# A change to a kernel

A Trainium2 kernel in raw Bass. Each change is traced through the code before it is run; then its result is given, and at the end why.

## The inputs

The reference program's inputs, by name, type and shape:

~~~text
x: float32 [32, 112, 320]
ctx_2048: float32 [32, 375, 512]
fside_S_0: float32 [112]
L0_xattn_Wq: float32 [320, 320]
L0_xattn_Wk: float32 [320, 512]
L0_xattn_Wv: float32 [320, 512]
L0_xattn_Wk_ip: float32 [320, 512]
L0_xattn_Wv_ip: float32 [320, 512]
L0_xattn_Wo: float32 [320, 320]
L0_xattn_bo: float32 [320]
L1_xattn_W_q: float32 [320, 320]
L1_xattn_W_k: float32 [512, 320]
L1_xattn_W_v: float32 [512, 320]
L1_xattn_W_k_ip: float32 [512, 320]
L1_xattn_W_v_ip: float32 [512, 320]
L1_xattn_W_out: float32 [320, 320]
L1_xattn_b_out: float32 [320]
~~~

## The kernel

This version passes the check below. Parts that the changes do not touch are left out, as marked.

~~~python
from contextlib import ExitStack
import concourse.bass as bass
from concourse import mybir
from concourse.alu_op_type import AluOpType as ALU
B, S, C, T, E = 32, 112, 320, 375, 512
H, D = 20, 16
TEXT0, TEXT1, NIP = 77, 371, 4
KW = 384
GH, NG = 4, 5
QW = GH * S
FV0, FV1 = D + 1, D + 1 + NIP
ROWS = [128, 128, 115]
PV_PARTS = [((0, 1), (2,), (3, 4)), ((0, 1, 2, 3), (4,))]
PV_SETS = ((0, 1, 2), (3, 4))
SETS_FROM = 2
EPS2 = 1e-24
QROWS = [(0, 3), (3 * D, 2), (5 * D, 1)]
KPART = [0, 0, 0, 1, 1, 2]
HALVES = [(0, 12), (12, 20)]
MT = [(0, 0), (128, 0), (192, 64)]
NI = B * NIP
GO = [0, T - NIP, T - NIP + 243]
TEXT_TILE = 3
QUAD = 4
KST_FIRST = [2, 0, 3, 1, 4, 5, 0, 1]
NT, NIT = QUAD * TEXT0, T - TEXT0
class Order:
    def __init__(self):
        self.stages, self.nth, self.many = [], {}, {}
        self.ring, self.slot, self.freed = {}, {}, {}
    def add(self, kind, *key):
        self.many[kind] = self.many.get(kind, 0) + 1
        self.nth[kind, key] = self.many[kind]
        self.stages.append((kind, key))
    def at(self, kind, *key):
        return self.nth[kind, key]
    def share(self, buffer, slots, what, signal, value):
        ends = self.ring.setdefault(buffer, [])
        self.slot[buffer, what] = len(ends) % slots
        self.freed[buffer, what] = ends[len(ends) - slots] if len(ends) >= slots else None
        ends.append((signal, value))
    def borrow(self, buffer, slots, what):
        ends = self.ring.get(buffer, [])
        self.slot[buffer, what] = len(ends) % slots
        self.freed[buffer, what] = ends[len(ends) - slots] if len(ends) >= slots else None
def stage_order():
# ... lines 47 to 49 left out
    def in_bank(what, signal, value):
        o.share("R", 3, what, signal, value)
    def flush():
        now = later[:]
        later.clear()
        for stage in now:
            o.add(*stage)
    def warm(bank, n):
        key = (o.many.get("warm", 0), bank, n)
        o.add("warm", *key)
        if bank == "R":
            o.borrow("R", 3, ("warm",) + key)
    def keys(b, l, m):
        o.add("k", b, l, m)
        in_bank(("k", b, l, m), "k_rem", o.at("k", b, l, m))
        o.share("rem", 2, ("k", b, l, m), "k_low", o.at("k", b, l, m))
    def text_keys(n):
        first = n // QUAD * QUAD + QUAD
        if n % QUAD and first < B:
            keys(first, "t", n % QUAD - 1)
            if n % QUAD == 3 and first + QUAD < B:
                o.add("text_ctx", first + QUAD)
    def queries(b, l):
        o.add("q", b, l)
        in_bank(("q", b, l), "q_rem", o.at("q", b, l))
    def text_values(b):
        o.add("v_mm", b, 0, TEXT_TILE)
        in_bank(("v", b, 0, TEXT_TILE), "v_copied", o.at("v_mm", b, 0, TEXT_TILE))
        flush()
        o.add("v", b, 0, TEXT_TILE)
# ... lines 80 to 122 left out
    def maxima(b, l, between):
        for h in range(0, H, 5):
            for h0, wide in ((h, True), (h + 3, False)):
                o.add("s_max", b, l, h0, wide)
                if wide:
                    o.share("ST", 1, ("s_max", b, l, h0), "s_max_read", o.at("s_max", b, l, h0, wide))
                else:
                    for part in ("PV", "NS"):
                        o.share(part, 1, ("s_max", b, l, h0), "s_max_read", o.at("s_max", b, l, h0, wide))
                between()
        return m_rows(b, l)
    def m_rows(b, l):
        yield
        o.add("m_T", b, l)
        in_bank(("m_T", b, l), "m_hi", o.at("m_T", b, l))
        yield
        o.add("m_split", b, l)
    def scores(b, l, g):
        n = uses[0]
        uses[0] += 1
        o.add("scores", b, l, g, n)
        if l == 0:
            o.share("ST", 1, ("scores", n), "p_whole", n + 1)
        return n
# ... lines 147 to 160 left out
    def groups0(b, between):
        prev = None
        for g in range(NG + 1):
            n = scores(b, 0, g) if g < NG else None
            between(g)
            if g in (3, 5):
                turn(b, 0, g // 2 - 1)
            if g:
                o.add("pv0", b, g - 1, prev)
                o.share("PV", 1, ("pv", prev), "pv_read", prev + 1)
            prev = n
    def turn(b, l, part):
        o.add("pvT", b, l, part)
        in_bank(("pvT", b, l, part), "pvT_read", o.at("pvT", b, l, part))
# ... lines 175 to 210 left out
        yield
        o.add("x1_T", b)
        in_bank(("x1_T", b), "x1_T_copied", o.at("x1_T", b))
        yield
        queries(b, 1)
    def finish1(b):
        o.add("v_ip", b)
        o.add("ns_copy", b)
        yield
        o.add("ns_T", b)
        in_bank(("ns_T", b), "d_bound", b + 1)
        yield
        o.add("fuse", b)
        yield
        o.add("ip_softmax", b)
        yield
        o.add("ip_T", b)
        in_bank(("ip_T", b), "ip_T_copied", o.at("ip_T", b))
        yield
        o.add("ip_mm", b)
        in_bank(("ip_mm", b), "ip_added", o.at("ip_mm", b))
        yield
        o.add("o_T", b, 1)
        in_bank(("o_T", b, 1), "o_T_copied", o.at("o_T", b, 1))
        yield
        o.add("o_mm", b, 1)
        in_bank(("o_mm", b, 1), "x_added", o.at("o_mm", b, 1))
        o.add("out", b)
    def take(pieces, n):
        for _ in range(n):
            next(pieces, None)
# ... lines 242 to 291 left out
    def among():
        n = next(gaps)
        if n:
            warm("R", n)
# ... lines 296 to 302 left out
    for b in range(B + 1):
# ... lines 304 to 306 left out
        first, last = iter(()), iter(())
        def among0(g):
            take(rows1, 1)
            if not b and g == 2:
                o.add("k_stack", 1, 0, 0)
            if not b and g == 3:
                o.add("ctx", 2)
            take(pieces, 1 if b + 1 < B and (b or g < 4) else 0)
            if g < 2:
                flush()
        def among1(g, end):
            if g or not end:
                take(first, 1)
            if b + 1 == B and g == 0 and not end:
                warm("NS", 9)
            if g == 0 and b + 1 < B:
                take(pieces, 1)
            if end and g == 2 and b < B:
                o.add("k_stack", b, 1, 0)
# ... lines 326 to 359 left out
        if b + 1 < B:
            o.add("xn", b + 1)
        if b and b + 2 < B:
            o.add("ctx", b + 2)
        if not b:
            o.add("text_rest", 1)
        count = [0]
        rows0 = iter(())
        def between():
            count[0] += 1
            if count[0] > 9:
                take(rows0, 1)
            if count[0] in (1, 2, 3, 5, 7, 9, 10):
                take(last, 1)
            if count[0] in (2, 4, 6, 8, 11, 12, 14, 16):
                take(pieces, 1)
            if not b and count[0] > 9:
                warm("R", (4, 0, 2, 3, 2, 3, 3)[count[0] - 10])
            if b + 1 == B:
                warm("R", 2)
        if b + 1 < B:
            rows0 = maxima(b + 1, 0, between)
            take(rows0, 1)
        if b + 1 == B:
            take(pieces, 4)
        if b < B:
            rows1 = maxima(b, 1, between)
            take(rows1, 1)
        if b + 1 == B:
            take(rows1, 9)
        take(rows0, 9)
        for n in (17, 0, 0, 2, 5, 3, 0):
            take(last, 1)
            if n and b == B:
                warm("R", n)
        take(pieces, 99)
    return o
class Waiter:
    def __init__(self, engine):
        self.engine, self.passed = engine, {}
    def wait_ge(self, sem, value):
        if self.passed.get(sem.name, 0) < value:
            self.passed[sem.name] = value
            self.engine.wait_ge(sem, value)
class Steps:
    def __init__(self):
        self.n = 0
    def one(self):
        self.n += 1
        return 1
def xattn_two_layers(nc, a, out):
    fp32, f32r, bf16 = mybir.dt.float32, mybir.dt.float32r, mybir.dt.bfloat16
    ACT, X = mybir.ActivationFunctionType, mybir.AxisListType.X
    ctx = ExitStack()
    with ctx:
        def sb(name, shape, dt=fp32):
            return ctx.enter_context(nc.sbuf_tensor(name, shape, dt))
        def pb(name, shape, dt=fp32):
            return ctx.enter_context(nc.psum_tensor(name, shape, dt))
        def sem(name):
            return ctx.enter_context(nc.semaphore(name))
        kd = [nc.dram_tensor(f"k_split{l}", [B, 3, C, T], bf16, kind="Internal").ap() for l in range(2)]
        qd = [nc.dram_tensor(f"q_split{l}", [B, 3, C, S], bf16, kind="Internal").ap() for l in range(2)]
        vipd = nc.dram_tensor("v_ip", [B * NIP, C], fp32, kind="Internal").ap()
# ... lines 424 to 434 left out
        Qs = [sb(f"Qs{i}", [102, H, S], bf16) for i in range(2)]
# ... lines 436 to 466 left out
        m1 = sb("m1", [S, H])
        mrem = sb("mrem", [2 * H, S])
        ms = sb("ms", [2 * H, 3, S], bf16)
        sip = [sb(f"sip{i}", [S, H, NIP]) for i in range(2)]
        num = sb("num", [S, H, NIP])
        zs = sb("zs", [S, H])
        zq = sb("zq", [S, H])
        d2 = sb("d2", [S, H])
        fus = [sb(f"fus{i}", [S, H, NIP]) for i in range(2)]
        sm = [sb(f"sm{i}", [S, H]) for i in range(3)]
# ... lines 477 to 495 left out
        vipf = pvt_all[:, 0:C]
        ST = pb("ST", [128, 3, 512])
        PN = pb("PN", [128, 2, 512])
        PV, NS = PN[:, 0, :], PN[:, 1, :]
        R = [pb(f"R{i}", [128, 512]) for i in range(3)]
        k_mm, k_hi, k_rem, k_mid, k_mid_act, k_low, k_ready = (
            sem(n) for n in ("k_mm", "k_hi", "k_rem", "k_mid", "k_mid_act", "k_low", "k_ready"))
        q_mm, q_hi, q_rem, q_mid, q_low = (sem(n) for n in ("q_mm", "q_hi", "q_rem", "q_mid", "q_low"))
        v_mm, v_copied = (sem(n) for n in ("v_mm", "v_copied"))
        c_hi, c_low, c_image, wk_hi, wk_low, c_pads = (
            sem(n) for n in ("c_hi", "c_low", "c_image", "wk_hi", "wk_low", "c_pads"))
        g_mm, g_hi, g_lo, g4_scaled, w4_copied = (sem(n) for n in ("g_mm", "g_hi", "g_lo", "g4_scaled", "w4_copied"))
        s_max_mm, s_max_read, m_T, m_hi, m_low = (
            sem(n) for n in ("s_max_mm", "s_max_read", "m_T", "m_hi", "m_low"))
        s_mm, p_whole, p_round, w_made = (sem(n) for n in ("s_mm", "p_whole", "p_round", "w_made"))
        pv_mm, pv_read, pvT, pvT_read, o_added = (sem(n) for n in ("pv_mm", "pv_read", "pvT", "pvT_read", "o_added"))
        y_mm, w_times_y, ns_added, ns_mm, ns_read, ns_T = (
            sem(n) for n in ("y_mm", "w_times_y", "ns_added", "ns_mm", "ns_read", "ns_T"))
        d_bound, d_root, fused, fus_less, ip_exp, ip_weights, ip_T, ip_T_copied, ip_mm, ip_added, num_read = (
            sem(n) for n in ("d_bound", "d_root", "fused", "fus_less", "ip_exp", "ip_weights", "ip_T", "ip_T_copied",
                             "ip_mm", "ip_added", "num_read"))
        o_T, o_T_copied, o_mm, x_added, x1_T, x1_T_copied = (
            sem(n) for n in ("o_T", "o_T_copied", "o_mm", "x_added", "x1_T", "x1_T_copied"))
        kip_mm, kip_hi, kip_rem, kip_mid, kip_low = (sem(n) for n in ("kip_mm", "kip_hi", "kip_rem", "kip_mid", "kip_low"))
        vip_mm, vip_copied, nip_mm, nip_max, nip_root, csq_made, ones_set, vbd_made = (
            sem(n) for n in ("vip_mm", "vip_copied", "nip_mm", "nip_max", "nip_root", "csq_made", "ones_set", "vbd_made"))
        pads_set, pool_set, oT_ones, v_mask, wv_hi, wv_low = (
            sem(n) for n in ("pads_set", "pool_set", "oT_ones", "v_mask", "wv_hi", "wv_low"))
        act_step, dve_step, pool_step = (sem(n) for n in ("act_step", "dve_step", "pool_step"))
        freed_by = {"k_rem": k_rem, "k_low": k_low, "q_rem": q_rem, "v_copied": v_copied, "g_lo": g_lo,
                    "m_hi": m_hi, "w_times_y": w_times_y, "o_T_copied": o_T_copied, "x_added": x_added,
                    "x1_T_copied": x1_T_copied, "d_bound": d_bound, "ip_T_copied": ip_T_copied, "ip_added": ip_added,
                    "kip_rem": kip_rem, "vip_copied": vip_copied, "nip_max": nip_max, "s_max_read": s_max_read,
                    "p_whole": p_whole, "p_round": p_round, "pv_read": pv_read, "pvT_read": pvT_read, "ns_read": ns_read}
# ... lines 530 to 535 left out
        d_m = [sem(f"d_m{i}") for i in range(2)]
# ... lines 537 to 541 left out
        at, slot = o.at, o.slot
        def k_width(key):
            return {"t": NT, 1: TEXT1}.get(key[1], NIT)
        def k_rows(key):
            b, l, m = key
            return ((0, 0, 64), (1, 64, 128)) if l is None or (l, m) == ("t", 2) else ((0 if l == "t" else l, 0, 128),)
        nk = {key: n - 1 for (kind, key), n in o.nth.items() if kind == "k"}
        def staged(j):
            return KST_FIRST[j] if j < len(KST_FIRST) else j % 2
        kw_count, kw_after, kws_of = {}, {}, {}
        for key, j in nk.items():
            parts = [range(key[0], key[0] + 1)]
            if key[1] == "t":
                parts = [range(1), range(1, 2), range(2, QUAD)] if j < len(KST_FIRST) else [range(key[0], key[0] + QUAD)]
            for l_, _, _ in k_rows(key):
                i = staged(j)
                for part in parts:
                    kw_count[l_, i] = kw_count.get((l_, i), 0) + 16 * len(part)
                    for b in part:
                        kws_of.setdefault((b, l_), {})[i] = kw_count[l_, i]
                kw_after.setdefault(j, []).append((d_kw[l_][i], kw_count[l_, i]))
        kst_before, last_in = {}, {}
        for j in range(len(nk)):
            kst_before[j], last_in[staged(j)] = last_in.get(staged(j)), j
        def free(w, buffer, what):
            if o.freed[buffer, what]:
                signal, value = o.freed[buffer, what]
                w.wait_ge(freed_by[signal], value)
        def context(b):
            return ctx_raw if b else ctx_raw0
        def rows(name):
            return a[name].rearrange("(k e) c -> e k c", e=128)
        def p0_place(g):
            return (p32[0][:], p32[1][:], w2[0], w2[1], p32[0][:])[g]
        def pv0_place(g):
            return ((PV, 0), (PV, 2 * S), (NS, 0), (PV, 0), (PV, 2 * S))[g]
        def v_place(l, t):
            if t == TEXT_TILE:
                return V0t, TEXT0
            n = (119 if l == 0 else 115) if t == 2 else 128
            return (V0 if l == 0 else V1)[0:n, t], n
        k_odd = {}
        for key, j in nk.items():
            k_odd[key] = sum(1 for i in nk.values() if i <= j and i % 2 == j % 2)
        def tensor(e):
            w = Waiter(e)
            for kind, key in o.stages:
# ... lines 589 to 718 left out
                elif kind == "s_max":
                    b, l, h0, wide = key
                    n, to = (3, ST) if wide else (2, PN)
                    w.wait_ge(d_kr[l][0 if h0 + n <= HALVES[0][1] else 1], 96 * (b + 1))
                    w.wait_ge(d_qr[l], 48 * (b + 1))
                    if wide:
# ... lines 725 to 730 left out
                    h = h0 + n - 1
                    e.matmul(to[0:S, n - 1, 0:T], Qs[l][0:96, h, :], Ks[l][0:96, h, 0:T], start=True,
                             stop=True).then_inc(s_max_mm, 1)
                elif kind == "m_T":
                    b, l = key
                    n = 2 * H if l == 0 else H
                    free(w, "R", ("m_T", b, l))
                    w.wait_ge(s_max_read, 8 * at("m_T", b, l))
                    e.transpose(R[slot["R", ("m_T", b, l)]][0:n, 0:S], (m0, m1)[l][:], ident[0:S, 0:S]).then_inc(m_T, 1)
                elif kind == "scores":
                    b, l, g, n = key
                    m = 102 if l == 0 else 100
                    w.wait_ge(d_m[l], (96, 48)[l] * (b + 1))
                    free(w, "ST", ("scores", n))
                    for u in range(3):
                        for h in range(GH):
                            if u < 2 or h < GH - 1:
                                e.matmul(ST[:, u, S * h:S * h + S], Ks[l][0:m, GH * g + h, 128 * u:128 * u + 128],
                                         Qs[l][0:m, GH * g + h, :], start=True, stop=True)
                    h = GH * g + GH - 1
                    e.matmul(ST[:, 2, S * GH - S:S * GH], Ks[l][0:m, h, 256:384], Qs[l][0:m, h, :], start=True,
                             stop=True).then_inc(s_mm, 1)
                elif kind == "pv0":
                    b, g, n = key
                    p = p32[n % 2]
# ... lines 756 to 899 left out
        def vector(e):
            w, own = Waiter(e), Steps()
            def tt(to, x, y, op):
                return e.tensor_tensor(to, x, y, op)
            def stt(to, x, s, y, op0, op1):
                return e.scalar_tensor_tensor(out=to, in0=x, scalar=s, in1=y, op0=op0, op1=op1)
            for kind, key in o.stages:
# ... lines 907 to 952 left out
                elif kind == "key_weights":
                    i, = key
                    for k in range(4):
                        w.wait_ge(wk_hi, 4 * i + k + 1)
                        tt(wkl[i][:, k, :], wkraw[i][:, k, :], wkh[i][:, k, :].bitcast(fp32), ALU.subtract).then_inc(wk_low, 1)
                elif kind == "weights":
                    l, = key
                    raw = (wkip, wvip, wv0raw)[l]
                    w.wait_ge(wv_hi, at("weights", l))
                    tt(wvl[l][:], raw, wvh[l][:].bitcast(fp32), ALU.subtract).then_inc(wv_low, 1)
                elif kind == "weights_done":
                    w.wait_ge(d_vw, 16)
                elif kind == "g":
# ... lines 966 to 970 left out
                    if t == 2:
                        lo.then_inc(dve_step, own.one())
                        r, made = R[slot["R", ("g", b, t)]], own.n
                        tt(g4[0:n, 2, :], r[0:n, T + 1:T + 1 + NIP], g4[0:n, 2, :], ALU.add).then_inc(dve_step, own.one())
                        w.wait_ge(dve_step, made)
                        lo_ = Gl[0:n, q:q + n]
                        tt(lo_, r[0:n, 0:n], lo_.bitcast(fp32), ALU.add)
                        w.wait_ge(dve_step, own.n)
                        tt(g4[0:n, 2, :], r[0:n, n:n + NIP], g4[0:n, 2, :], ALU.add).then_inc(g_lo, 1)
                        continue
                    if gw > n:
                        lo = tt(Gl[0:n, q + n:q + gw], ps[:, n:gw], Gh[0:n, q + n:q + gw].bitcast(fp32), ALU.subtract)
                    lo.then_inc(g_lo, 1)
                elif kind == "q":
# ... lines 985 to 988 left out
                    if i > 1:
                        w.wait_ge(q_low, i - 1)
                    stt(qrem[:], ps, 0.25, qst[:, :, 0, :], ALU.mult, ALU.subtract).then_inc(q_rem, 1)
                    w.wait_ge(q_rem, i)
                    e.tensor_copy(qst[:, :, 1, :], qrem[:]).then_inc(q_mid, 1)
                elif kind == "s_max":
                    b, l, h0, wide = key
                    n, to = (3, ST) if wide else (2, PN)
                    w.wait_ge(s_max_mm, at("s_max", *key))
                    if h0 == 0 and ("m_T", (b - 1, l)) in o.nth:
                        w.wait_ge(m_T, at("m_T", b - 1, l))
                    if l == 0:
                        e.reduce_max(m0[:, h0:h0 + n], to[0:S, 0:n, 0:TEXT0], X)
                        e.reduce_max(m0[:, H + h0:H + h0 + n], to[0:S, 0:n, TEXT0:T], X).then_inc(s_max_read, 1)
                    else:
                        if b >= 2:
                            w.wait_ge(fused, b - 1)
                        e.reduce_max(m1[:, h0:h0 + n], to[0:S, 0:n, 0:TEXT1], X)
                        e.tensor_copy(sip[b % 2][:, h0:h0 + n, :], to[0:S, 0:n, TEXT1:T]).then_inc(s_max_read, 1)
                elif kind == "p_round":
                    n, = key
                    k = at("p_round", n)
                    w.wait_ge(p_round, k)
                    w.wait_ge(c_low, 4 * min(B, (k - 1) // NG + 3))
                    for m in range(2):
                        for signal, value in kw_after[nk[0, "t", m]]:
                            w.wait_ge(signal, value)
                    if k > 2:
                        w.wait_ge(ns_mm, k - 2)
                    stt(w2[n % 2], p32[n % 2][:], 2.0, pr[n % 2][:].bitcast(fp32), ALU.mult, ALU.subtract).then_inc(w_made, 1)
                elif kind == "y":
                    b, g, n = key
                    k = at("p_round", n)
                    for j in range(3):
# ... lines 1023 to 1025 left out
                        wj = w2[n % 2][0:nj, QW * j:QW * j + QW]
                        tt(wj, R[slot["R", ("y", n, j)]][0:nj, 0:QW], wj, ALU.mult).then_inc(w_times_y, 1)
                elif kind == "pvT":
                    b, l, part = key
# ... lines 1030 to 1035 left out
                    if l == 0:
# ... lines 1037 to 1041 left out
                        if b >= 2:
                            w.wait_ge(o_T, at("o_T", b - 2, 1))
                        e.reciprocal(z, ps[:, :, D:D + 1]).then_inc(dve_step, own.one())
                        w.wait_ge(dve_step, own.n)
                        tt(acc[:, 0:nb, :], ps[:, :, 0:D], z.to_broadcast([S, nb, D]), ALU.mult).then_inc(pvT_read, 1)
                        w.wait_ge(pvT_read, i)
                        halves = acc[:, 0:nb, :].rearrange("p (g c h) d -> p g c (h d)", c=2, h=GH)
                        tt(o_sum[:, c0:c0 + D * nb // 2].rearrange("p (g f) -> p g f", f=GH * D), halves[:, :, 0, :],
                           halves[:, :, 1, :], ALU.add).then_inc(o_added, 1)
                    else:
                        h0 = 4 * GH * part
                        if b:
                            w.wait_ge(num_read, b)
                            w.wait_ge(o_T, at("o_T", b - 1, 1))
                        w.wait_ge(o_T, at("o_T", min(b + 1, B - 1), 0))
                        e.reciprocal(z, ps[:, :, D:D + 1]).then_inc(dve_step, own.one())
                        e.tensor_copy(zs[:, h0:h0 + nb].unsqueeze(2), ps[:, :, D:D + 1])
                        e.tensor_copy(num[:, h0:h0 + nb, :], ps[:, :, D + 1:FV1])
                        w.wait_ge(dve_step, own.n)
                        tt(o_sum[:, D * h0:D * h0 + D * nb].rearrange("p (h d) -> p h d", d=D), ps[:, :, 0:D],
                           z.to_broadcast([S, nb, D]), ALU.mult).then_inc(pvT_read, 1)
                elif kind == "o_mm":
                    b, l = key
                    r, x_ = R[slot["R", ("o_mm", b, l)]], x1[b % 2]
                    w.wait_ge(o_mm, at("o_mm", b, l))
                    if l == 0:
                        w.wait_ge(d_xn, 16 * (b + 1))
                        if b >= 2:
                            w.wait_ge(d_out[b % 2], 16 * (b // 2))
                        tt(x_[:], r[0:S, 0:C], xn[:], ALU.add).then_inc(x_added, 1)
                    else:
                        w.wait_ge(x1_T, b + 1)
                        tt(x_[:], r[0:S, 0:C], x_[:], ALU.add).then_inc(x_added, 1)
                elif kind == "ns_T":
                    b, = key
                    w.wait_ge(pvT_read, at("pvT", b, 1, 1))
                    tt(zq[:], zs[:], zs[:], ALU.mult).then_inc(dve_step, own.one())
                    w.wait_ge(ns_T, b + 1)
                    w.wait_ge(dve_step, own.n)
                    stt(d2[:].rearrange("p (g h) -> p g h", h=GH), zq[:].rearrange("p (g h) -> p g h", h=GH), EPS2 / 2,
                        R[slot["R", ("ns_T", b)]][0:S, 0:128].rearrange("p (h g) -> p g h", g=32)[:, 0:NG], ALU.mult,
                        ALU.max).then_inc(d_bound, 1)
                elif kind == "fuse":
                    b, = key
                    f0, f1 = fus
                    w.wait_ge(d_root, b + 1)
                    e.reciprocal(sm[0][:], d2[:]).then_inc(dve_step, own.one())
                    w.wait_ge(dve_step, own.n)
                    tt(f1[:], num[:], sm[0][:].unsqueeze(2).to_broadcast([S, H, NIP]), ALU.mult).then_inc(num_read, 1)
                    w.wait_ge(num_read, b + 1)
                    tt(f0[:], f1[:], sip[b % 2][:], ALU.add).then_inc(fused, 1)
                    w.wait_ge(fused, b + 1)
                    e.reduce_max(sm[1][:], f0[:], X).then_inc(dve_step, own.one())
                    w.wait_ge(dve_step, own.n)
                    tt(f1[:], f0[:], sm[1][:].unsqueeze(2).to_broadcast([S, H, NIP]), ALU.subtract).then_inc(fus_less, 1)
                elif kind == "ip_softmax":
                    b, = key
                    f0, f1 = fus
                    w.wait_ge(ip_exp, b + 1)
                    e.reduce_sum(sm[1][:], f0[:], X).then_inc(dve_step, own.one())
                    w.wait_ge(dve_step, own.n)
                    e.reciprocal(sm[2][:], sm[1][:]).then_inc(dve_step, own.one())
                    w.wait_ge(dve_step, own.n)
                    if b:
                        w.wait_ge(ip_T, b)
                    w.wait_ge(d_load["small"], 48)
                    stt(f1[:], f0[:], side[:, 0:1], sm[2][:].unsqueeze(2).to_broadcast([S, H, NIP]), ALU.mult,
                        ALU.mult).then_inc(ip_weights, 1)
                elif kind == "ip_mm":
                    b, = key
                    w.wait_ge(ip_mm, b + 1)
                    tt(o_sum[:], R[slot["R", ("ip_mm", b)]][0:S, 0:C], o_sum[:], ALU.add).then_inc(ip_added, 1)
        def scalar(e):
            w = Waiter(e)
            def copy(to, x, scale=1.0):
                return e.activation(to, x, ACT.Copy, scale=scale)
            for kind, key in o.stages:
                if kind == "start":
                    w.wait_ge(pool_set, 1)
                elif kind == "split":
# ... lines 1122 to 1126 left out
                    for k in range(4):
                        copy(ch[b % 2][:, k, 0:T], context(b)[:, k, :]).then_inc(c_hi, 1)
                elif kind == "key_weights":
                    i, = key
                    w.wait_ge(d_load[("wkip0", "wk1")[i]], 16)
                    for k in range(4):
                        copy(wkh[i][:, k, :], wkraw[i][:, k, :]).then_inc(wk_hi, 1)
                elif kind == "k":
                    b, l, m = key
# ... lines 1136 to 1138 left out
                    if kst_before[j] is not None:
                        for signal, value in kw_after[kst_before[j]]:
                            w.wait_ge(signal, value)
                    if key == (0, "t", 2):
                        w.wait_ge(c_low, 4)
                    copy(s[:, 0, 0:n], r[:, 0:n]).then_inc(k_hi, 1)
                    if j % 2 == 0:
                        w.wait_ge(k_rem, j + 1)
                        copy(s[:, 1, 0:n], rem[slot["rem", ("k",) + key]][:, 0:n]).then_inc(k_mid_act, 1)
                elif kind == "image_keys":
                    for m in range(3):
                        w.wait_ge(kip_mm, m + 1)
                        copy(kip[:, m, 0, :], R[slot["R", ("image_keys", m)]][:, 0:NI]).then_inc(kip_hi, 1)
                elif kind == "image_values":
                    nv = ninv[:].rearrange("p b n -> p (b n)")
# ... lines 1154 to 1158 left out
                elif kind == "v_mask":
                    w.wait_ge(d_load["mip"], 16)
                    for signal, value in kw_after[5]:
                        w.wait_ge(signal, value)
                elif kind == "weights":
                    l, = key
                    w.wait_ge(d_load[("wvip0", "wv1", "wv0")[l]], 16)
                    copy(wvh[l][:], (wkip, wvip, wv0raw)[l]).then_inc(wv_hi, 1)
                elif kind == "weights_done":
                    w.wait_ge(wv_low, 3)
                    w.wait_ge(d_vw, 16)
                elif kind == "v":
# ... lines 1171 to 1175 left out
                    if b:
                        w.wait_ge(pv_mm, pv_nth["pv1" if l else "pv0", b - 1])
                    copy(to[:, :, 0:D], ps, scale).then_inc(v_copied, 1)
                elif kind == "g":
                    b, t = key
# ... lines 1181 to 1187 left out
                    if gw > n:
                        copy(Gh[0:n, q + n:q + gw], ps[:, n:gw])
                    copy(g4[0:n, t, :], ps[:, gw:gw + NIP]).then_inc(g_hi, 1)
                elif kind == "w4":
                    b, = key
                    w.wait_ge(g4_scaled, b + 1)
                    if b:
                        w.wait_ge(pv_mm, pv_nth["pv1", b - 1])
                    copy(V1[:, :, :, D + 1:FV1], g4[:].unsqueeze(2).to_broadcast([128, 3, H, NIP])).then_inc(w4_copied, 1)
                elif kind == "q":
                    b, l = key
                    ps = R[slot["R", ("q",) + key]][:, 0:384].rearrange("p (m q) -> p m q", m=3)[:, :, 0:S]
                    i = at("q", b, l)
                    w.wait_ge(q_mm, i)
                    if i > 1:
                        w.wait_ge(d_qw[q_before[key][1]], 48 * (q_before[key][0] + 1))
                    copy(qst[:, :, 0, :], ps, 0.25).then_inc(q_hi, 1)
                elif kind == "m_T":
                    b, l = key
                    n, i = 2 * H if l == 0 else H, at("m_T", b, l)
                    r = R[slot["R", ("m_T", b, l)]]
                    w.wait_ge(m_T, i)
                    if i > 1:
                        w.wait_ge(d_m[m_before[key][1]], (96, 48)[m_before[key][1]] * (m_before[key][0] + 1))
                    copy(mrem[0:n, :], r[0:n, 0:S], -1.0)
                    copy(ms[0:n, 0, :], r[0:n, 0:S], -1.0).then_inc(m_hi, 1)
                elif kind == "scores":
                    b, l, g, n = key
                    st = ST[:, :, 0:QW]
                    to = p32[n % 2][:]
                    w.wait_ge(s_mm, n + 1)
                    if l == 0 and b < SETS_FROM:
                        if n >= 2:
                            w.wait_ge(pv_mm, n - 1)
                    elif l == 0:
                        to = p0_place(g)
# ... lines 1224 to 1228 left out
                    else:
                        w.wait_ge(pv_mm, n - min(g, 1))
                        if g > 1:
                            w.wait_ge(w_made, NG * b + g - 1)
                    e.activation(to.rearrange("p (u q) -> p u q", u=3), st, ACT.Exp).then_inc(p_whole, 1)
                elif kind == "pv0_set":
                    b, which, first = key
# ... lines 1236 to 1239 left out
                    if which == 0:
                        w.wait_ge(pvT, at("pvT", b - 1, 0, 1))
                        w.wait_ge(pv_mm, first + 3)
                        copy(pvt[0][:, 2, :], NS[:, 0:2 * S]).then_inc(pv_read, 1)
                elif kind in ("pv0", "pv1"):
                    b, g, n = key
# ... lines 1246 to 1250 left out
                    elif l:
                        for signal, value in kw_after[nk[0, "t", 2]]:
                            w.wait_ge(signal, value)
                    copy(pvt[l][:, g, :], PV[:, 0:(2 - l) * S]).then_inc(pv_read, 1)
                elif kind == "p_round":
                    n, = key
                    k = at("p_round", n)
                    if k > 2:
                        w.wait_ge(y_mm, 3 * (k - 2))
                        w.wait_ge(w_made, k - 2)
                    e.activation(pr[n % 2][:].rearrange("p (u q) -> p u q", u=3), ST[:, :, 0:QW], ACT.Exp).then_inc(p_round, 1)
                elif kind == "o_T":
                    b, l = key
# ... lines 1264 to 1272 left out
                    copy(oT[:, 0:2, :], r[:, 0:2 * S].rearrange("p (k q) -> p k q", k=2))
                    copy(oT[0:64, 2, :], r[0:64, 2 * S:3 * S]).then_inc(o_T_copied, 1)
                elif kind == "x1_T":
                    b, = key
# ... lines 1277 to 1279 left out
                    copy(x1T[:, 0:2, 0:S], r[:, 0:2 * S].rearrange("p (k q) -> p k q", k=2))
                    copy(x1T[0:64, 2, 0:S], r[0:64, 2 * S:3 * S]).then_inc(x1_T_copied, 1)
                elif kind == "ns_copy":
                    b, = key
                    w.wait_ge(ns_mm, NG * (b + 1))
                    if b:
                        w.wait_ge(ns_T, b)
                    copy(nss[:], NS[:, 0:S]).then_inc(ns_read, 1)
                    e.preload_act_table(ACT.Sqrt)
                elif kind == "ns_T":
                    b, = key
                    w.wait_ge(d_bound, b + 1)
                    e.activation(d2[:], d2[:], ACT.Sqrt, scale=2.0).then_inc(d_root, 1)
                    e.preload_act_table(ACT.Exp)
                elif kind == "fuse":
                    b, = key
                    w.wait_ge(fus_less, b + 1)
                    e.activation(fus[0][:], fus[1][:], ACT.Exp).then_inc(ip_exp, 1)
                elif kind == "ip_T":
                    b, = key
                    w.wait_ge(ip_T, b + 1)
                    if b:
                        w.wait_ge(ip_mm, b)
                    copy(prT[:], R[slot["R", ("ip_T", b)]][0:H * NIP, 0:S]).then_inc(ip_T_copied, 1)
        def gpsimd(e):
            w, own = Waiter(e), Steps()
            def less(to, x, y):
                return e.tensor_tensor(to, x, y, ALU.subtract)
            for kind, key in o.stages:
                if kind == "w4":
# ... lines 1310 to 1312 left out
                    e.tensor_tensor(g4[:], g4[:], ninv[:, b, :].unsqueeze(1).to_broadcast([128, 3, NIP]),
                                    ALU.mult).then_inc(g4_scaled, 1)
                elif kind == "start":
                    for i in range(2):
# ... lines 1317 to 1329 left out
                elif kind == "k":
# ... lines 1331 to 1338 left out
                    if key in ready_nth:
# ... lines 1340 to 1342 left out
                        w.wait_ge(kip_low, 3)
                        e.tensor_copy(s[r0:128, :, n:n + NIP], kip[r0:128, mk, :, NIP * b:NIP * b + NIP]).then_inc(k_ready, 1)
                        w.wait_ge(k_ready, ready_nth[key])
                elif kind == "split":
# ... lines 1347 to 1379 left out
        def sync(e):
            w = Waiter(e)
            def load(name):
                simple = {"wk0": (wkt[:], rows("wk0")), "wkip0": (wkraw[0], rows("wkip0")), "cip": (cip, rows("cip")),
                          "wkip1": (wkip, rows("wkip1")), "wq0": (wq[0][:], rows("wq0")), "mip": (mip[:], a["mip"]),
                          "ident": (ident[:], a["ident"]), "wvip1": (wvip, rows("wvip1")), "wk1": (wkraw[1], rows("wk1")),
                          "wv0": (wv0raw, rows("wv0")), "wvip0": (wkip, rows("wvip0")), "wo0": (wo[0][:], rows("wo0")),
                          "wq1": (wq[1][:], rows("wq1")), "wo1": (wo[1][:], rows("wo1")), "wv1": (wvip, rows("wv1"))}
                e.dma_start(*simple[name]).then_inc(d_load[name], 16)
            for kind, key in o.stages:
# ... lines 1390 to 1449 left out
                elif kind == "k":
# ... lines 1451 to 1456 left out
                    for l_, r0, r1 in k_rows(key):
                        if l == "t":
                            for i in range(1 if j < len(KST_FIRST) else QUAD):
                                e.dma_start(kd[l_][b + i][:, c0:c0 + r1 - r0, 0:TEXT0].rearrange("a r t -> r a t"),
                                            kst[staged(j)][r0:r1, :, TEXT0 * i:TEXT0 * i + TEXT0]).then_inc(
                                                d_kw[l_][staged(j)], 16)
                        else:
                            t0 = 0 if l == 1 else TEXT0
                            e.dma_start(kd[l_][b][:, c0:c0 + r1 - r0, t0:T].rearrange("a r t -> r a t"),
                                        kst[staged(j)][r0:r1, :, 0:T - t0]).then_inc(d_kw[l_][staged(j)], 16)
                elif kind == "text_rest":
                    for m in range(3):
                        j = nk[0, "t", m]
                        for l, r0, r1 in k_rows((0, "t", m)):
                            for i in (range(1, 2), range(2, QUAD))[key[0]]:
                                e.dma_start(kd[l][i][:, 128 * m:128 * m + r1 - r0, 0:TEXT0].rearrange("a r t -> r a t"),
                                            kst[staged(j)][r0:r1, :, TEXT0 * i:TEXT0 * i + TEXT0]).then_inc(
                                                d_kw[l][staged(j)], 16)
                elif kind == "k_stack":
                    b, l, part = key
                    h0, h1 = HALVES[part]
                    for i, value in kws_of[b, l].items():
                        w.wait_ge(d_kw[l][i], value)
                    if b:
                        w.wait_ge(s_mm, s_nth[b - 1, l, 2 if part == 0 else 4])
                    for g in range(6):
                        e.dma_start(Ks[l][D * g:D * g + D, h0:h1, 0:T],
                                    kd[l][b, KPART[g], D * h0:D * h1, :].rearrange("(h d) t -> d h t", d=D)).then_inc(
                                        d_kr[l][part], 16)
                elif kind == "q":
                    b, l = key
                    w.wait_ge(q_low, at("q", b, l))
                    for m, (c0, r0) in enumerate(MT):
                        e.dma_start(qd[l][b][:, c0 + r0:c0 + 128, :].rearrange("a r q -> r a q"),
                                    qst[r0:128, m, :, :]).then_inc(d_qw[l], 16)
                elif kind == "q_stack":
                    b, l = key
                    w.wait_ge(d_qw[l], 48 * (b + 1))
                    if b:
                        w.wait_ge(s_mm, s_nth[b - 1, l, 4])
                    for r0, parts in QROWS:
                        e.dma_start(Qs[l][r0:r0 + D * parts, :, :],
                                    qd[l][b, 0:parts].rearrange("a (d h) q -> (a d) h q", d=D)).then_inc(d_qr[l], 16)
                elif kind == "m_split":
                    b, l = key
                    w.wait_ge(m_low, at("m_split", b, l))
                    if b:
                        w.wait_ge(s_mm, s_nth[b - 1, l, 4])
                    for c in range(2 if l == 0 else 1):
                        for u in range(3):
                            r0 = 96 + 3 * c + u
                            e.dma_start(Qs[l][r0:r0 + 1, :, :], ms[H * c:H * c + H, u, :]).then_inc(d_m[l], 16)
                elif kind == "v_ip":
                    b, = key
                    w.wait_ge(d_vw, 16)
                    if b:
                        w.wait_ge(ip_mm, b)
                    e.dma_start(vbd[:], vipd[NIP * b:NIP * b + NIP, :].rearrange("(a n) c -> a n c", a=1).to_broadcast(
                        [H, NIP, C])).then_inc(d_v, 16)
                elif kind == "out":
                    b, = key
                    w.wait_ge(x_added, at("o_mm", b, 1))
                    e.dma_start(out[b], x1[b % 2][:]).then_inc(d_out[b % 2], 16)
            w.wait_ge(d_out[0], 16 * (B // 2))
            w.wait_ge(d_out[1], 16 * (B // 2))
        pv_nth, s_nth, ready_nth, q_before, m_before = {}, {}, {}, {}, {}
        q_last, m_last = None, None
        for kind, key in o.stages:
# ... lines 1525 to 1542 left out
def kernel(**inputs):
# ... lines 1544 to 1550 left out
    wk1 = g["L1_xattn_W_k"]
    def padded(w, *below):
        o = np.zeros((384, C), np.float32)
        o[0:C] = w
        for r in below:
            o[C] = r
        return o
    def by_dimension(w):
        return w.reshape(C, H, D).transpose(0, 2, 1).reshape(C, C)
    xT = np.zeros((384, B * S + 16), np.float32)
    xT[0:C, 0:B * S] = x.reshape(B * S, C).T
    kones0 = np.zeros((6, KW), ml_dtypes.bfloat16)
    kones0[0:3, 0:TEXT0] = 1
    kones0[3:6, TEXT0:KW] = 1
    kones1 = np.ones((4, KW), ml_dtypes.bfloat16)
    kones1[3, 0:TEXT1] = 0
    kones1[3, TEXT1:KW] = -1e30
    sel = np.zeros((128, NG, NG), np.float32)
    for i in range(NG):
        sel[:, i, i] = 1
    mip = np.ones((128, 1), np.float32)
    mip[0:TEXT0] = 0
    bmask = np.zeros((H, NIP, H, D), ml_dtypes.bfloat16)
    for h in range(H):
        bmask[h, :, h, :] = 1
    arrays = {
# ... lines 1577 to 1597 left out
    a = {k[3:]: nc.dram_tensor(k, v.shape, mybir.dt.from_np(v.dtype), kind="ExternalInput").ap() for k, v in arrays.items()}
    out = nc.dram_tensor("out_0", (B, S, C), mybir.dt.float32, kind="ExternalOutput").ap()
# ... lines 1600 to 1602 left out
~~~

## The check

Each version is built for the chip and then run in the instruction-level simulator with its race detector on. The run must end, and the outputs must be finite and agree with the reference within bounds. A version can fail by a data race, a semaphore race, a deadlock, NaN or inf, wrong values, a read of memory that it has not written, or a refusal by the build. The simulator fills memory that was never written with NaN and refuses most reads of bytes that still belong to an earlier tile.

## Change 1, to the kernel above

~~~diff
--- before.py
+++ after.py
@@ -220,10 +220,9 @@
         o.add("ns_T", b)
         in_bank(("ns_T", b), "d_bound", b + 1)
         yield
-        o.add("fuse", b)
-        yield
-        o.add("ip_softmax", b)
-        yield
+        for step in ("root_inverse", "sem", "fuse", "fuse_max", "fuse_less", "ip_sum", "ip_inverse", "ip_softmax"):
+            o.add(step, b)
+            yield
         o.add("ip_T", b)
         in_bank(("ip_T", b), "ip_T_copied", o.at("ip_T", b))
         yield
@@ -369,9 +368,11 @@
             count[0] += 1
             if count[0] > 9:
                 take(rows0, 1)
-            if count[0] in (1, 2, 3, 5, 7, 9, 10):
+            if b + 1 == B:
+                take(last, (0, 1, 5, 3, 0, 1, 0, 1, 0, 1, 1)[count[0]])
+            elif count[0] != 13:
                 take(last, 1)
-            if count[0] in (2, 4, 6, 8, 11, 12, 14, 16):
+            if count[0] in ((2, 3, 5, 6, 8, 11, 13, 15) if 0 < b < B - 1 else (2, 4, 6, 8, 11, 12, 14, 16)):
                 take(pieces, 1)
             if not b and count[0] > 9:
                 warm("R", (4, 0, 2, 3, 2, 3, 3)[count[0] - 10])
@@ -388,7 +389,7 @@
         if b + 1 == B:
             take(rows1, 9)
         take(rows0, 9)
-        for n in (17, 0, 0, 2, 5, 3, 0):
+        for n in (17, 0, 0, 0, 0, 0, 0, 0, 0, 2, 5, 3, 0):
             take(last, 1)
             if n and b == B:
                 warm("R", n)
@@ -505,8 +506,8 @@
         c_hi, c_low, c_image, wk_hi, wk_low, c_pads = (
             sem(n) for n in ("c_hi", "c_low", "c_image", "wk_hi", "wk_low", "c_pads"))
         g_mm, g_hi, g_lo, g4_scaled, w4_copied = (sem(n) for n in ("g_mm", "g_hi", "g_lo", "g4_scaled", "w4_copied"))
-        s_max_mm, s_max_read, m_T, m_hi, m_low = (
-            sem(n) for n in ("s_max_mm", "s_max_read", "m_T", "m_hi", "m_low"))
+        s_max_mm, s_max_read, sip_read, m_T, m_hi, m_low = (
+            sem(n) for n in ("s_max_mm", "s_max_read", "sip_read", "m_T", "m_hi", "m_low"))
         s_mm, p_whole, p_round, w_made = (sem(n) for n in ("s_mm", "p_whole", "p_round", "w_made"))
         pv_mm, pv_read, pvT, pvT_read, o_added = (sem(n) for n in ("pv_mm", "pv_read", "pvT", "pvT_read", "o_added"))
         y_mm, w_times_y, ns_added, ns_mm, ns_read, ns_T = (
@@ -514,6 +515,8 @@
         d_bound, d_root, fused, fus_less, ip_exp, ip_weights, ip_T, ip_T_copied, ip_mm, ip_added, num_read = (
             sem(n) for n in ("d_bound", "d_root", "fused", "fus_less", "ip_exp", "ip_weights", "ip_T", "ip_T_copied",
                              "ip_mm", "ip_added", "num_read"))
+        root_inverted, ip_max, ip_summed, ip_inverted = (
+            sem(n) for n in ("root_inverted", "ip_max", "ip_summed", "ip_inverted"))
         o_T, o_T_copied, o_mm, x_added, x1_T, x1_T_copied = (
             sem(n) for n in ("o_T", "o_T_copied", "o_mm", "x_added", "x1_T", "x1_T_copied"))
         kip_mm, kip_hi, kip_rem, kip_mid, kip_low = (sem(n) for n in ("kip_mm", "kip_hi", "kip_rem", "kip_mid", "kip_low"))
@@ -563,10 +566,16 @@
         kst_before, last_in = {}, {}
         for j in range(len(nk)):
             kst_before[j], last_in[staged(j)] = last_in.get(staged(j)), j
+        image_reads = [0]
+        for kind, key in o.stages:
+            if kind == "s_max":
+                image_reads.append(image_reads[-1] + key[1])
         def free(w, buffer, what):
             if o.freed[buffer, what]:
                 signal, value = o.freed[buffer, what]
                 w.wait_ge(freed_by[signal], value)
+                if signal == "s_max_read" and image_reads[value]:
+                    w.wait_ge(sip_read, image_reads[value])
         def context(b):
             return ctx_raw if b else ctx_raw0
         def rows(name):
@@ -740,7 +749,7 @@
                 elif kind == "scores":
                     b, l, g, n = key
                     m = 102 if l == 0 else 100
-                    w.wait_ge(d_m[l], (96, 48)[l] * (b + 1))
+                    w.wait_ge(d_m[l], 48 * (b + 1))
                     free(w, "ST", ("scores", n))
                     for u in range(3):
                         for h in range(GH):
@@ -1001,10 +1010,7 @@
                         e.reduce_max(m0[:, h0:h0 + n], to[0:S, 0:n, 0:TEXT0], X)
                         e.reduce_max(m0[:, H + h0:H + h0 + n], to[0:S, 0:n, TEXT0:T], X).then_inc(s_max_read, 1)
                     else:
-                        if b >= 2:
-                            w.wait_ge(fused, b - 1)
-                        e.reduce_max(m1[:, h0:h0 + n], to[0:S, 0:n, 0:TEXT1], X)
-                        e.tensor_copy(sip[b % 2][:, h0:h0 + n, :], to[0:S, 0:n, TEXT1:T]).then_inc(s_max_read, 1)
+                        e.reduce_max(m1[:, h0:h0 + n], to[0:S, 0:n, 0:TEXT1], X).then_inc(s_max_read, 1)
                 elif kind == "p_round":
                     n, = key
                     k = at("p_round", n)
@@ -1081,27 +1087,42 @@
                     stt(d2[:].rearrange("p (g h) -> p g h", h=GH), zq[:].rearrange("p (g h) -> p g h", h=GH), EPS2 / 2,
                         R[slot["R", ("ns_T", b)]][0:S, 0:128].rearrange("p (h g) -> p g h", g=32)[:, 0:NG], ALU.mult,
                         ALU.max).then_inc(d_bound, 1)
+                elif kind == "root_inverse":
+                    b, = key
+                    w.wait_ge(d_root, b + 1)
+                    e.reciprocal(sm[0][:], d2[:]).then_inc(root_inverted, 1)
+                elif kind == "sem":
+                    b, = key
+                    f1 = fus[1]
+                    w.wait_ge(root_inverted, b + 1)
+                    tt(f1[:], num[:], sm[0][:].unsqueeze(2).to_broadcast([S, H, NIP]), ALU.mult).then_inc(num_read, 1)
                 elif kind == "fuse":
                     b, = key
                     f0, f1 = fus
-                    w.wait_ge(d_root, b + 1)
-                    e.reciprocal(sm[0][:], d2[:]).then_inc(dve_step, own.one())
-                    w.wait_ge(dve_step, own.n)
-                    tt(f1[:], num[:], sm[0][:].unsqueeze(2).to_broadcast([S, H, NIP]), ALU.mult).then_inc(num_read, 1)
                     w.wait_ge(num_read, b + 1)
+                    w.wait_ge(sip_read, 8 * (b + 1))
                     tt(f0[:], f1[:], sip[b % 2][:], ALU.add).then_inc(fused, 1)
+                elif kind == "fuse_max":
+                    b, = key
                     w.wait_ge(fused, b + 1)
-                    e.reduce_max(sm[1][:], f0[:], X).then_inc(dve_step, own.one())
-                    w.wait_ge(dve_step, own.n)
+                    e.reduce_max(sm[1][:], fus[0][:], X).then_inc(ip_max, 1)
+                elif kind == "fuse_less":
+                    b, = key
+                    f0, f1 = fus
+                    w.wait_ge(ip_max, b + 1)
                     tt(f1[:], f0[:], sm[1][:].unsqueeze(2).to_broadcast([S, H, NIP]), ALU.subtract).then_inc(fus_less, 1)
+                elif kind == "ip_sum":
+                    b, = key
+                    w.wait_ge(ip_exp, b + 1)
+                    e.reduce_sum(sm[1][:], fus[0][:], X).then_inc(ip_summed, 1)
+                elif kind == "ip_inverse":
+                    b, = key
+                    w.wait_ge(ip_summed, b + 1)
+                    e.reciprocal(sm[2][:], sm[1][:]).then_inc(ip_inverted, 1)
                 elif kind == "ip_softmax":
                     b, = key
                     f0, f1 = fus
-                    w.wait_ge(ip_exp, b + 1)
-                    e.reduce_sum(sm[1][:], f0[:], X).then_inc(dve_step, own.one())
-                    w.wait_ge(dve_step, own.n)
-                    e.reciprocal(sm[2][:], sm[1][:]).then_inc(dve_step, own.one())
-                    w.wait_ge(dve_step, own.n)
+                    w.wait_ge(ip_inverted, b + 1)
                     if b:
                         w.wait_ge(ip_T, b)
                     w.wait_ge(d_load["small"], 48)
@@ -1208,7 +1229,7 @@
                     r = R[slot["R", ("m_T", b, l)]]
                     w.wait_ge(m_T, i)
                     if i > 1:
-                        w.wait_ge(d_m[m_before[key][1]], (96, 48)[m_before[key][1]] * (m_before[key][0] + 1))
+                        w.wait_ge(d_m[m_before[key][1]], 48 * (m_before[key][0] + 1))
                     copy(mrem[0:n, :], r[0:n, 0:S], -1.0)
                     copy(ms[0:n, 0, :], r[0:n, 0:S], -1.0).then_inc(m_hi, 1)
                 elif kind == "scores":
@@ -1291,7 +1312,14 @@
                     w.wait_ge(d_bound, b + 1)
                     e.activation(d2[:], d2[:], ACT.Sqrt, scale=2.0).then_inc(d_root, 1)
                     e.preload_act_table(ACT.Exp)
-                elif kind == "fuse":
+                elif kind == "s_max" and key[1] == 1:
+                    b, l, h0, wide = key
+                    n, to = (3, ST) if wide else (2, PN)
+                    w.wait_ge(s_max_read, at("s_max", *key))
+                    if b >= 2:
+                        w.wait_ge(fused, b - 1)
+                    copy(sip[b % 2][:, h0:h0 + n, :], to[0:S, 0:n, TEXT1:T]).then_inc(sip_read, 1)
+                elif kind == "fuse_less":
                     b, = key
                     w.wait_ge(fus_less, b + 1)
                     e.activation(fus[0][:], fus[1][:], ACT.Exp).then_inc(ip_exp, 1)
@@ -1502,10 +1530,10 @@
                     w.wait_ge(m_low, at("m_split", b, l))
                     if b:
                         w.wait_ge(s_mm, s_nth[b - 1, l, 4])
-                    for c in range(2 if l == 0 else 1):
-                        for u in range(3):
-                            r0 = 96 + 3 * c + u
-                            e.dma_start(Qs[l][r0:r0 + 1, :, :], ms[H * c:H * c + H, u, :]).then_inc(d_m[l], 16)
+                    rn = 2 - l
+                    for u in range(3):
+                        r0 = 96 + rn * u
+                        e.dma_start(Qs[l][r0:r0 + rn, :, :], ms[0:H * rn, u, :]).then_inc(d_m[l], 16)
                 elif kind == "v_ip":
                     b, = key
                     w.wait_ge(d_vw, 16)
@@ -1560,8 +1588,8 @@
     xT = np.zeros((384, B * S + 16), np.float32)
     xT[0:C, 0:B * S] = x.reshape(B * S, C).T
     kones0 = np.zeros((6, KW), ml_dtypes.bfloat16)
-    kones0[0:3, 0:TEXT0] = 1
-    kones0[3:6, TEXT0:KW] = 1
+    kones0[0:6:2, 0:TEXT0] = 1
+    kones0[1:6:2, TEXT0:KW] = 1
     kones1 = np.ones((4, KW), ml_dtypes.bfloat16)
     kones1[3, 0:TEXT1] = 0
     kones1[3, TEXT1:KW] = -1e30
~~~

### Trace

1. The hunks, in order.
- `finish1`: two stages become eight, so 8 pieces become 14.
- `between`: new counts for `take(last)` and `take(pieces)`, which moves the order of the R ring.
- Final loop: 7 takes become 13.
- Five new semaphores: `sip_read`, `root_inverted`, `ip_max`, `ip_summed`, `ip_inverted`.
- `image_reads`, and a `sip_read` wait in `free` (ST, PV, NS).
- Tensor `scores` and scalar `m_T`: the `d_m` target becomes `48 * (b + 1)`.
- Vector `s_max`, layer 1: the `sip` copy and the `fused` wait leave.
- Vector fuse chain is split (`sm`, `fus`, `d2`, `num`, `sip`).
- Scalar gains the `sip` copy from PSUM; its Exp moves to `fuse_less`.
- Sync `m_split`: three DMAs into `Qs` rows 96 to 101.
- `kones0` rows are interleaved.

2. Does the new tuple overrun? It has 11 entries, indices 0 to 10. `maxima` calls `between` twice for each h in 0, 5, 10, 15, so 8 times. At b = 31 the test `b + 1 < B` is false, only `maxima(31, 1)` runs, and `count` goes 1 to 8. The index stays inside, and the takes sum to 1+5+3+0+1+0+1+0 = 11.

3. Are all 14 pieces emitted? At b = 1 to 30 `count` runs 1 to 16, giving 15 takes, plus 13 after. At b = 31 it is 11 plus 13. At b = 32 only the final loop runs, with 13 takes for 14 pieces. The passing code had 7 takes for 8 pieces, so one piece is taken where `last` is assigned, in lines left out. Six pieces and six takes were added, so the balance of one is kept and `out` of the last batch is emitted.

4. Does `free` cover the new reader? `image_reads[i]` sums `key[1]` over the first i `s_max` stages, and `value` is the 1-based `at("s_max")`. Take a layer-1 group whose stages are N+1 to N+8 with P earlier copies. Stage N+1 (ST, h0 = 0) gives `sip_read` P+1, and N+2 (PN, h0 = 3) gives P+2. Stage N+3 reuses ST: `freed` is (`s_max_read`, N+1), so the tensor also waits `sip_read >= P+1`. Stage N+4 waits P+2 for PV and NS. For the last batch P = 248, and N+8 gives 256 = 8 × 32. After a layer-0 stage the entry names only older copies, which earlier stages produce. The calls to `free` in tensor `s_max` and `pv0` are left out; the printed `free(w, "ST", ("scores", n))` picks up the new wait.

5. Can two engines meet in one PSUM bank? The Trainium skill, "PSUM — Partial Sum Buffer", says any two engines on the same bank and quadrant collide, even two readers. The scalar copy waits `s_max_read >= at("s_max", *key)`, which `reduce_max(m1...)` itself now increments. The vector's read of that tensor is therefore complete. Meanwhile the vector moves to the other tensor, ST being three banks and PN two others. Its next read of the same banks waits on `s_max_mm`, whose matmuls waited on `sip_read` by step 4. Reader, reader and writer are chained.

6. The buffer `sip[b % 2]`. The scalar writes heads 0:3, 3:5, up to 18:20, columns 371:375, width 4 = NIP, so all 20 heads are written. ScalarE may read PSUM and write fp32 to SBUF. The reader `fuse` waits `sip_read >= 8 * (b + 1)`: 8 for b = 0, 128 for b = 15, 256 for b = 31. One engine increments it once per copy. The overwrite at b = 2 waits `fused >= 1`, which is `fuse(0)`, the previous reader of `sip[0]`; the removed vector wait travelled with the copy. `fuse(b - 2)` is an earlier stage, since the vector already waited for it at this same stage.

7. Neighbours on the scalar queue. A copy can now fall between `preload_act_table(ACT.Sqrt)` and the Sqrt. The Trainium skill, "ScalarE: Activation LUTs", says copy is in every table set, so no wrong function is evaluated.

8. The split chain. Each read follows a wait on its writer: `d_root`, `root_inverted`, `num_read`, `fused`, `ip_max`, `fus_less`, `ip_exp`, `ip_summed`, `ip_inverted`, each at b + 1 and each incremented once per batch. The overwrites:
- `ip_sum` rewrites `sm[1]` after `ip_exp`, which follows `fus_less`, its reader.
- `fuse_max(b)` rewrites `sm[1]` after the vector passed `ip_inverted >= b`.
- `ns_T(b)` rewrites `d2` after `root_inverted >= b`.
- `sem(b)` rewrites `f1` after the vector's `w.wait_ge(ip_mm, ...)` of batch b - 1, which comes after that batch's `ip_T`.

`own.n` is a running counter, so the dropped `dve_step` increments leave the other waits consistent.

9. The `m_split` DMAs. For l = 0, rn = 2 and r0 = 96, 98, 100, so rows 96 to 101 of the 102 are written. The destination holds 2 × 20 × 112 = 4480 elements and the source `ms[0:40, u, :]` holds 40 × 112 = 4480. Source partitions 0 to 19 come from `m0[:, 0:H]`, the text maxima, and fill row r0. Partitions 20 to 39 are the image maxima and fill r0 + 1. `kones0` now has text ones in rows 0, 2, 4 and image ones in rows 1, 3, 5, which matches. For l = 1, rn = 1 and rows 96 to 98 come from `ms[0:20]`, as before. Both sides take partitions from dim 0 only. How the builder pairs a 2-partition side with a 40-partition side, the Trainium skill does not say.

10. `d_m` counts. Three DMAs of 16 give 48 per batch for either layer: 48, 768 at b = 15, 1536 at b = 31. Both printed waits ask for the full count. The next batch's DMAs are held by `w.wait_ge(s_mm, s_nth[b - 1, l, 4])`, so no later increment can fill an earlier wait.

11. Can the new order deadlock? Every new wait names the same stage on another engine or an earlier stage. On the R ring, `slot` and `freed` are recomputed from the order. In a middle trip the users are `ns_T` at count 1, `m_T` and `ip_T` at 10, `ip_mm` at 11, `o_T` at 12 and `o_mm` at 14. Each is released within its own stage by `d_bound`, `m_hi`, `ip_T_copied`, `ip_added`, `o_T_copied` or `x_added`. After the piece at count 8, three allocations pass, so `ip_mm` reuses that piece's slot before the piece at 11. This needs the piece's reader to be emitted already. In the printed `text_values` the `v` stage directly follows `v_mm`, and `keys` releases within its stage. `ahead` and `values` are left out.

12. Space. No buffer is added, and five semaphores are small growth.

13. Weighing. No printed line gives a fault that is certain. The possible ones rank as follows: a builder objection to the two-row DMA, a ring stall from the moved pieces, and an uncovered PV or NS writer in unprinted code. The riskiest new access is the scalar read of ST and PN. It is closed before by `w.wait_ge(s_max_read, at("s_max", *key))` and after by `w.wait_ge(sip_read, image_reads[value])`. The version is expected to pass.

Verdict before the run: it passes the check (chance of passing: 71 in 100).

### Result

The version passed the check. It also gave the right result on a Trainium2 chip.

## Why change 1 passed

A near version failed with a data race:

~~~text
PsumBankConflict: PSUM bank conflict (core 0): Activation READ(ST) and the earlier DVE READ(ST) both use PSUM bank 0, partitions 0-31, and nothing orders them: the earlier instruction is DVE instruction #107 and engine Activation is only synchronized with DVE instructions through #104.
Prior Instruction I-23957 : DVE TensorReduce wait:S[s_max_mm]>=17 out=[dt.float32@m1_set:[[20, 112], [1, 3]]] in=[dt.float32@ST_set:[[1536, 112], [512, 3], [1, 371]]] op=AluOpType.max axis=AxisListType.X  update:S[s_max_read]++1
[cut]
~~~

From that version to this one:

~~~diff
--- before.py
+++ after.py
@@ -1316,5 +1316,5 @@
                     b, l, h0, wide = key
                     n, to = (3, ST) if wide else (2, PN)
-                    w.wait_ge(s_max_mm, at("s_max", *key))
+                    w.wait_ge(s_max_read, at("s_max", *key))
                     if b >= 2:
                         w.wait_ge(fused, b - 1)
~~~

The change moves the `sip` copy from the vector to the scalar engine, so two engines now read the same `ST` or `PN` banks. The rule comes from the Trainium skill, "PSUM — Partial Sum Buffer": two engines on one bank and quadrant collide, reads against reads included, even at disjoint columns. Here `reduce_max` reads columns 0:371 and the copy reads 371:375 of the same banks. In the kernel above both reads stood on the vector, so no second engine was involved.

The near version waited on `s_max_mm`, which orders the copy after the matmul only, so both readers were released together. The message names that pair: Activation READ(ST) against TensorReduce I-23957, which writes `m1` from 371 columns of three banks after `s_max_mm>=17`, with Activation synchronized through #104 while the reduce is #107.

This version waits with `w.wait_ge(s_max_read, at("s_max", *key))`. The layer-1 `reduce_max` itself increments that semaphore, so the copy starts after it completes. On the other side, `w.wait_ge(sip_read, image_reads[value])` in `free` holds the next matmul into those banks until the copy ends; removing it was not run. By the same skill page, the near version on a chip would likely raise `PSUM_COLLISION` and read wrong data (not run).

The trace in hindsight. Step 5 decided it: it named the collision of two readers and closed it with the `s_max_read` wait, the line the near version lacked.

Step 3 inferred the one extra take from left-out lines. Step 4 relied on unprinted `free` calls in tensor `s_max` and `pv0`, and step 11 on unprinted `ahead` and `values`.

The pass settles the three doubts of step 13: the build accepts the two-row DMA into `Qs`, the R ring does not stall, and the race detector reported no uncovered writer of PV or NS. The correct chip result supports the row pairing with `kones0`.

To carry over. When a change moves one of two reads of one PSUM bank and quadrant to another engine, check that one of the two reads waits on the other's completion, not only on the matmul, even where the columns are disjoint. Check also that the next matmul into that bank is ordered after both readers.
